# A change to a kernel

A Trainium2 kernel in raw Bass. Each change is traced through the code before it is run; then its result is given, and at the end why.

## The inputs

The reference program's inputs, by name, type and shape:

~~~text
L0_attn_x: float32 [2, 1024, 512]
L0_attn_Wq: float32 [512, 512]
L0_attn_Wk: float32 [128, 512]
L0_attn_Wv: float32 [128, 512]
L0_attn_memory: float32 [128, 128]
L0_attn_memory_norm: float32 [128, 1]
L0_attn_memory_weight: float32 [1]
L0_ffn_gate_w: float32 [512, 8]
L0_ffn_w0: float32 [8, 512, 1024]
L0_ffn_w1: float32 [8, 512, 1024]
L0_ffn_wo: float32 [8, 1024, 512]
L0_ffn_decoder_segment_ids: int32 [4, 512]
L0_ffn_decoder_positions: int32 [4, 512]
L0_c: float32 [2, 512]
L0_wmod: float32 [512, 3072]
~~~

## The kernel

This version passes the check below. Parts that the changes do not touch are left out, as marked.

~~~python
from contextlib import ExitStack
import concourse.bass as bass
from concourse import mybir
F32 = mybir.dt.float32
BF16 = mybir.dt.bfloat16
F32R = mybir.dt.float32r
I32 = mybir.dt.int32
ALU = mybir.AluOpType
ACT = mybir.ActivationFunctionType
AX = mybir.AxisListType.X
P = 128
BATCH, SEQ, D = 2, 1024, 512
TILES = BATCH * SEQ // P
TPB = SEQ // P
KD = D // P
NQ, NH, DH = 4, 8, 16
KV = NH * DH
GROUPS = BATCH * NH
# ... lines 19 to 21 left out
CHUNK = 512
STEPS = (SEQ // CHUNK) * TPB
EXPERTS, HIDDEN = 8, 1024
KH = HIDDEN // P
SLOT_TILES = 2 * TILES + EXPERTS - 1
EPS = 1e-5
# ... lines 28 to 34 left out
    def done(self, instruction):
        instruction.then_inc(self.semaphore, 1)
        self.count += 1
    def sync(self):
        self.engine.wait_ge(self.semaphore, self.base + self.count)
class Core:
    def __init__(self, nc, stack):
        self.nc, self.stack = nc, stack
        self.psum = stack.enter_context(nc.psum_tensor("psum", [P, 8, 512], F32))
    def sb(self, name, shape, dtype=F32):
        return self.stack.enter_context(self.nc.sbuf_tensor(name, shape, dtype))
    def place_arena(self):
        self.base = -(-self.nc.sbuf_base // 64) * 64
        self.arena = self.place("arena", 0, [ARENA])
    def place(self, name, word, shape, dtype=F32):
        return self.nc.alloc_sbuf_tensor_at(name, [P] + shape, dtype, offset=self.base + 4 * word)
    def sem(self, name):
        return self.stack.enter_context(self.nc.semaphore(name))
    def at(self, word, shape, dtype=F32):
        n = 1
        for s in shape:
            n *= s
        words = n if dtype is not BF16 else n // 2
        assert word + words <= ARENA
        view = self.arena[:, word:word + words]
        if dtype is not F32:
            view = view.bitcast(dtype)
        if len(shape) > 1:
            names = "abcd"[:len(shape)]
            view = view.rearrange(f"p ({' '.join(names)}) -> p {' '.join(names)}",
                                  **dict(zip(names[1:], shape[1:])))
        return view
ARENA = 35072
AT_PARTS = 5120 + 2 * NQ * CHUNK
AT_KV = 16384
AT_Q = AT_KV + TILES * 2 * KV
AT_STAGE = AT_Q + TILES * D
AT_MOD = ARENA
AT_X = AT_MOD + BATCH * 6 * D
AT_GATE_ATT = AT_X + TILES * D
MATRIX = KD * HIDDEN
CUT = 2 * MATRIX + MATRIX // 2
AT_WO = 2 * 2 * CUT
# ... lines 78 to 84 stand in the diff
    w_high = core.place("wqkv_high", 3 * KD * D, [KD, WIDTH], F32R)
    hT = core.place("hT_parts", AT_STAGE + 1024, [2, 2, KD, P], F32R)
    LOW, HIGH = 0, 1
# ... lines 88 to 94 stand in the diff
    m.gate_mem = core.at(AT_STAGE + 4608, [BATCH, D])
    m.zeros = core.at(AT_STAGE + 5632, [D])
    silu_c = core.at(6 * KD * D + KD * WIDTH, [BATCH, KD, P])
    mod_tmp = core.at(AT_STAGE + 3072, [BATCH, D])
    ps_hT = core.psum[:, 0, :]
    ps_q = core.psum[:, 1, :]
    ps_kv = core.psum[:, 2, 0:2 * KV]
    ps_eluT = core.psum[:, 3, :]
    ps_mem = core.psum[:, 4:6, :].rearrange("p b (g n) -> p (b g) n", g=2)
    ps_mod = core.psum[:, 6:8, :]
    c_loaded, mw_loaded, consts_loaded, wqkv_loaded, memn_loaded = (
        core.sem(n) for n in ("c_loaded", "mw_loaded", "consts_loaded", "wqkv_loaded", "memn_loaded"))
    x_loaded = [core.sem(f"x_loaded{b}") for b in range(BATCH)]
    wmod_loaded = [core.sem(f"wmod_loaded{n}") for n in range(3)]
    wmod_b_loaded = core.sem("wmod_b_loaded")
    exp_c, exp_mw, silu_ready, mod_psum, mod_stored, mod_signed = (
        core.sem(n) for n in ("exp_c", "exp_mw", "silu_ready", "mod_psum", "mod_stored", "mod_signed"))
    var_ready, std_ready, h_ready, hT_psum, high_ready, low_ready, q_psum, kv_psum, q_stored, kv_stored = (
        core.sem(n) for n in ("var_ready", "std_ready", "h_ready", "hT_psum", "h_high_ready", "h_low_ready", "q_psum",
                              "kv_psum", "q_stored", "kv_stored"))
    min_ready, exp_ready, elu_ready, eluT_psum, eluT_ready, mem_psum, mem_used = (
        core.sem(n) for n in ("min_ready", "exp_ready", "elu_ready", "eluT_psum", "eluT_ready",
                              "mem_psum", "mem_used"))
# ... lines 118 to 124 stand in the diff
            sp.dma_start(m.c_cols[:, :], dram.c).then_inc(c_loaded, 16)
            sp.dma_start(m.mw[:, 0:1], dram.mw.partition_broadcast(P)).then_inc(mw_loaded, 16)
            sp.dma_start(m.consts[:, :], dram.consts).then_inc(consts_loaded, 16)
            xs = dram.x.rearrange("(i p) d -> p i d", p=P)
            wm = dram.wmod.rearrange("(k p) (n d) -> n p k d", p=P, n=6)
            sp.dma_start(wmod[:, SCALE_A], wm[SCALE_A]).then_inc(wmod_loaded[SCALE_A], 16)
# ... lines 131 to 143 stand in the diff
            sp.wait_ge(slots_zeroed, 16)
# ... lines 145 to 154 stand in the diff
            pool.drain()
            nc.gpsimd.tensor_scalar(sign, sign, -1.0, None, ALU.add)
            pool.drain()
            nc.gpsimd.tensor_tensor(g, g, sign, ALU.mult)
            pool.drain()
            nc.gpsimd.tensor_scalar(g, g, 0.25, None, ALU.max)
            pool.drain()
            nc.gpsimd.tensor_tensor(m.gate_b[:, :, :], g, sign, ALU.mult)
            pool.drain()
        @block.scalar
        def _(act):
            act.wait_ge(c_loaded, 16)
            nc.scalar.activation(m.c_exp[:, :], m.c_cols[:, :], ACT.Exp, scale=-1.0).then_inc(exp_c, 1)
            act.wait_ge(mw_loaded, 16)
            nc.scalar.activation(m.mw[:, 1:2], m.mw[:, 0:1], ACT.Exp, scale=-1.0).then_inc(exp_mw, 1)
            act.wait_ge(consts_loaded, 16)
            nc.scalar.copy(m.ident16[:, :], m.ident[:, :])
            def keep_modulation(pieces):
                for n in pieces:
                    for b in range(BATCH):
                        act.wait_ge(mod_psum, 2 * n + b + 1)
# ... lines 176 to 190 stand in the diff
                nc.scalar.copy(hT[:, u, HIGH], ps_hT.rearrange("p (k s) -> p k s", k=KD)).then_inc(high_ready, 1)
            def store_tile(i):
                act.wait_ge(q_psum, i + 1)
                nc.scalar.copy(m.q[:, i, :], ps_q).then_inc(q_stored, 1)
                act.wait_ge(kv_psum, i + 1)
                nc.scalar.copy(m.kv[:, i, :], ps_kv).then_inc(kv_stored, 1)
            def elu_exp(i):
                act.wait_ge(min_ready, i + 1)
                nc.scalar.activation(q_min, q_min, ACT.Exp).then_inc(exp_ready, 1)
# ... lines 200 to 206 stand in the diff
                store_tile(i)
                elu_turned(i - 1)
            keep_modulation((2,))
            turned_tile(0, 0)
# ... lines 211 to 220 stand in the diff
            elu_turned(TILES - 2)
            elu_exp(TILES - 1)
            elu_turned(TILES - 1)
        @block.vector
        def _(dve):
            own = Chain(dve, dve_own)
            dve.wait_ge(exp_c, 1)
            own.done(nc.vector.tensor_scalar(m.c_exp[:, :], m.c_exp[:, :], 1.0, None, ALU.add))
            own.sync()
            own.done(nc.vector.reciprocal(m.c_exp[:, :], m.c_exp[:, :]))
            own.sync()
            own.done(nc.vector.tensor_tensor(m.c_exp[:, :], m.c_exp[:, :], m.c_cols[:, :], ALU.mult))
            own.sync()
            nc.vector.tensor_copy(
                silu_c, m.c_exp[:, :].rearrange("p (k b) -> p b k", b=BATCH)[:, :, :, None]
                .to_broadcast([P, BATCH, KD, P])).then_inc(silu_ready, 1)
            dve.wait_ge(exp_mw, 1)
            own.done(nc.vector.tensor_scalar(m.mw[:, 1:2], m.mw[:, 1:2], 1.0, None, ALU.add))
            own.sync()
# ... lines 240 to 258 stand in the diff
                own.done(nc.vector.tensor_scalar(mod_tmp, g, 0.0, 2.0, ALU.is_ge, ALU.mult))
                own.sync()
                own.done(nc.vector.tensor_scalar(mod_tmp, mod_tmp, -1.0, None, ALU.add))
                own.done(nc.vector.scalar_tensor_tensor(g, g, -1.0, g, ALU.mult, ALU.max))
                own.sync()
                own.done(nc.vector.scalar_tensor_tensor(g, g, 0.25, mod_tmp, ALU.max, ALU.mult))
                own.sync()
                own.done(nc.vector.tensor_scalar(m.gate_mem[:, :, :], g, m.mw[:, 2:3], None, ALU.mult))
                own.done(nc.vector.tensor_scalar(m.gate_att[:, :, :], g, m.mw[:, 3:4], None, ALU.mult))
                own.sync()
            def normalise(i, u, own):
                wait(dve, hT_psum, i - 1)
                own.done(nc.vector.scalar_tensor_tensor(
                    h_tok[u], m.x[:, i, :], m.mean[:, bass.ds(i, 1)], m.mod[:, i // TPB, SCALE_A, :],
                    ALU.subtract, ALU.mult))
                own.sync()
                nc.vector.scalar_tensor_tensor(
                    h_tok[u], h_tok[u], m.rstd[:, bass.ds(i, 1)], m.mod[:, i // TPB, SHIFT_A, :],
                    ALU.mult, ALU.add).then_inc(h_ready, 1)
            def low_part(i, u):
# ... lines 279 to 294 stand in the diff
                own.sync()
                for g in range(NQ):
                    last = nc.vector.scalar_tensor_tensor(
                        mem_out[:, g * KV:(g + 1) * KV], ps_mem[:, g, 0:KV], m.mem_den[:, g:g + 1],
                        m.gate_mem[:, i // TPB, g * KV:(g + 1) * KV], ALU.mult, ALU.mult)
                last.then_inc(mem_used, 1)
                dve.wait_ge(mem_used, i + 1)
# ... lines 302 to 324 stand in the diff
                step(2 * j + 1, 1, in_loop)
# ... lines 326 to 335 stand in the diff
        def _(pe):
            pe.wait_ge(silu_ready, 1)
            def modulate(pieces):
                for n in pieces:
                    pe.wait_ge(wmod_loaded[order[n]], 16)
                    for b in range(BATCH):
                        wait(pe, mod_stored, 2 * (n - 1) + b + 1)
                        for k in range(KD):
# ... lines 344 to 356 stand in the diff
                for k in range(KD):
                    last = nc.tensor.transpose(ps_hT[:, k * P:(k + 1) * P], h_tok[u][:, k * P:(k + 1) * P],
                                               m.ident)
                last.then_inc(hT_psum, 1)
            def project(ps, u, columns, done):
                for k in range(KD):
                    for p, (h_part, w) in enumerate(((HIGH, w_high), (HIGH, w_low), (LOW, w_high))):
                        last = nc.tensor.matmul(ps, hT[:, u, h_part, k, :], w[:, k, columns],
                                                start=k + p == 0, stop=k == KD - 1 and p == 2)
                last.then_inc(done, 1)
            def project_q(i, u):
                pe.wait_ge(low_ready, i + 1)
                wait(pe, q_stored, i)
                project(ps_q, u, slice(0, D), q_psum)
            def project_kv(i, u):
                wait(pe, kv_stored, i)
                project(ps_kv, u, slice(D, WIDTH), kv_psum)
            def turn_elu(i):
                pe.wait_ge(elu_ready, i + 1)
                wait(pe, eluT_ready, i)
                for g in range(NQ):
                    last = nc.tensor.transpose(ps_eluT[:, g * P:(g + 1) * P], elu[:, g * P:(g + 1) * P], m.ident)
                last.then_inc(eluT_psum, 1)
            def remember(i):
                pe.wait_ge(eluT_ready, i + 1)
                wait(pe, mem_used, i)
                for g in range(NQ):
                    last = nc.tensor.matmul(ps_mem[:, g, 0:KV + 1], eluT[:, g, :], memn[:, 0:KV + 1],
# ... lines 385 to 393 left out
            pe.wait_ge(consts_loaded, 16)
            turn_tile(0, 0)
            pe.wait_ge(memn_loaded, 16)
            turn_tile(1, 1)
            pe.wait_ge(w_low_ready, 1)
            project_q(0, 0)
            project_kv(0, 0)
            turn_tile(2, 0)
# ... lines 402 to 411 stand in the diff
            project_kv(TILES - 1, 1)
            turn_elu(TILES - 2)
# ... lines 414 to 429 stand in the diff
    k = m.kv[:, bass.ds(b * TPB, TPB), bass.ds(h * DH, DH)]
    qp = m.q_parts.rearrange("p t g (j d) -> p t g j d", j=PARTS)
    kp = m.k_parts.rearrange("p t (j d) -> p t j d", j=PARTS)
    nc.gpsimd.tensor_copy(qp[:, :, :, 0, :], q)
    nc.gpsimd.tensor_copy(kp[:, :, 0, :], k)
    pool.drain()
    nc.gpsimd.tensor_tensor(m.rest, q, qp[:, :, :, 0, :], ALU.subtract)
    nc.gpsimd.tensor_tensor(m.rest_k, k, kp[:, :, 0, :], ALU.subtract)
# ... lines 438 to 445 left out
    nc.gpsimd.tensor_tensor(qp[:, :, :, 5, :], m.rest, qp[:, :, :, 3, :], ALU.subtract)
    nc.gpsimd.tensor_tensor(kp[:, :, 2, :], m.rest_k, kp[:, :, 1, :], ALU.subtract)
# ... lines 448 to 450 left out
def attention_order(now, ahead, behind):
    if not now and ahead:
        events = [("turn", 0), ("turn", 1)]
        for head in range(NQ):
            if head < NQ - 1:
# ... lines 456 to 472 left out
    for k in range(STEPS):
        for n in range(NQ + 1):
            if n == NQ and (k or behind):
                events.append(("out", k - 1))
            peak(peaks_in_step.get(k, (1, 1, 1, 1, 0))[n])
            if n < NQ:
                events.append(("score", NQ * k + n))
# ... lines 480 to 484 left out
def attend(nc, core, m, dram):
    q_parts, k_parts = m.q_parts, m.k_parts
    qT = core.at(0, [2, NQ, SEQ], BF16)
    kT = core.at(4096, [2, SEQ], BF16)
    probs = [core.at(5120 + 2048 * u, [NQ, CHUNK]) for u in range(2)]
    values = core.at(12288, [TPB, 32])
# ... lines 491 to 494 left out
    peak_parts = core.at(13152, [4, SHIFT, NQ], BF16)
    shift_T = core.at(13184, [CHUNK], BF16)
    denom = core.at(13440, [4, NQ])
# ... lines 498 to 504 left out
    (in_turn_bank, out_of_turn_bank, peak_psum, peak_used, peak_found, shift_ready,
     shift_loaded, score_psum, exp_done, out_done, values_ready, out_stored, given, taken, kT_ones,
     dve_own) = (
        core.sem(n) for n in (
# ... lines 509 to 526 left out
    with nc.Block() as block:
        @block.sync
        def _(sp):
            def load_shift(n, par, c, passed):
                sp.wait_ge(out_of_turn_bank, passed)
                sp.dma_start(qT[ROWS:ROWS + SHIFT, par, :, c * CHUNK:(c + 1) * CHUNK],
                             shift_T[0:SHIFT * NQ, :]).then_inc(shift_loaded, 16)
# ... lines 534 to 543 left out
        def _(pool):
            def split(n):
                lead_in = isinstance(n, int) and n == 1
                pool.wait_ge(in_turn_bank, turns_before(n - 2) + turn_place(not lead_in, True, NQ))
                pool.wait_ge(kT_ones, 3)
                split_group(nc, pool, m, n)
            def stage_values(n):
# ... lines 551 to 553 left out
                nc.gpsimd.tensor_copy(values[:, :, 0:DH],
                                      m.kv[:, bass.ds(b * TPB, TPB), bass.ds(h * DH + KV, DH)]).then_inc(values_ready, 1)
            def find_shift(n, c, passed):
# ... lines 557 to 560 left out
                nc.gpsimd.tensor_tensor(minus_peak, no_peak, peak, ALU.subtract)
# ... lines 562 to 564 left out
                nc.gpsimd.tensor_tensor(left, whole, part[0], ALU.subtract)
# ... lines 566 to 568 left out
                nc.gpsimd.tensor_tensor(part[2], left, part[1], ALU.subtract).then_inc(shift_ready, 1)
# ... lines 570 to 578 left out
            def add_output(g, c):
# ... lines 580 to 582 left out
                tiles = bass.ds(b * TPB + 4 * c, 4)
                part, into = (v[:, tiles, :].rearrange("p t (h w) -> p t h w", h=NQ)[:, :, :, bass.ds(h * DH, DH)]
                              for v in (m.q, m.x))
                gate = m.gate_att[:, b, :].rearrange("p (h w) -> p h w", h=NQ)[:, :, bass.ds(h * DH, DH)]
                nc.gpsimd.tensor_tensor(part, part, gate[:, None].to_broadcast([P, 4, NQ, DH]), ALU.mult)
                pool.drain()
                nc.gpsimd.tensor_tensor(into, into, part, ALU.add)
# ... lines 590 to 607 left out
        def _(pe):
# ... lines 609 to 613 left out
            def turn(g, now, ahead, behind):
# ... lines 615 to 617 left out
                for what, n in attention_order(now, ahead, behind):
                    if what == "turn":
# ... lines 620 to 622 left out
                        for t in range(TPB):
# ... lines 624 to 627 left out
                    elif what == "shift":
                        into_turn_bank(before, g, takes if before == "give" else passed)
                        pe.wait_ge(shift_ready, 2 * g + (2 if n else 3))
                        for t in range(4):
                            last = nc.tensor.transpose(ps_turn16[0:SHIFT * NQ, t * P:(t + 1) * P],
# ... lines 633 to 646 left out
                    elif what == "score":
                        k, head = n // NQ, n % NQ
                        c, t = k // TPB, k % TPB
# ... lines 650 to 652 left out
                        if n % (NQ * TPB) == 0:
# ... lines 654 to 659 left out
                    elif what == "out":
                        c, t = n // TPB, n % TPB
# ... lines 662 to 665 left out
                        pe.wait_ge(exp_done, UNITS * g + NQ * (n + 1))
                        for head in range(NQ):
                            last = nc.tensor.matmul(ps_out[32 * head:32 * head + 32, :], values[:, t, :],
                                                    probs[n % 2][:, head, :], start=t == 0, stop=t == TPB - 1)
# ... lines 670 to 681 left out
        def _(act):
            def turn(g, *parts):
                passed = turns_before(g)
                par = (g + 1) % 2
                for what, n in attention_order(*parts):
                    if what == "turn":
                        if n != 1:
                            act.wait_ge(in_turn_bank, passed + 1)
                            target = kT[0:ROWS, par, :] if n == 0 else qT[0:ROWS, par, n - 1, :]
                            nc.scalar.copy(target, ps_turn16[0:ROWS, :]).then_inc(out_of_turn_bank, 1)
                        passed = passed + 1
                    elif what == "shift":
                        act.wait_ge(in_turn_bank, passed + 1)
                        wait(act, shift_loaded, 16 * (2 * g + (1 if n else 2)))
                        nc.scalar.copy(shift_T[0:SHIFT * NQ, :], ps_turn16[0:SHIFT * NQ, 0:CHUNK]).then_inc(out_of_turn_bank, 1)
                        passed = passed + 1
                    elif what == "score":
                        k, head = n // NQ, n % NQ
# ... lines 700 to 704 left out
                    elif what == "out" and n in (TPB - 1, -1):
                        act.wait_ge(out_done, STEPS * g + n + 1 + FREE)
                        wait(act, given, 2 * g + n // TPB)
                        nc.scalar.copy(out_T, ps_out).then_inc(out_stored, 1)
# ... lines 709 to 711 left out
        def _(dve):
            def turn(g, *parts):
# ... lines 714 to 716 left out
                for what, n in attention_order(*parts):
# ... lines 718 to 731 left out
                    elif what == "give":
                        dve.wait_ge(given, 2 * g + n + 1)
                        o = ps_turn.rearrange("p (t h w) -> p t h w", t=4, h=NQ)
                        own.done(nc.vector.reciprocal(denom, o[:, :, :, DH]))
# ... lines 736 to 738 left out
                        target = m.q[:, bass.ds(b * TPB + 4 * c, 4), :].rearrange(
                            "p t (h w) -> p t h w", h=NQ)[:, :, :, bass.ds(h * DH, DH)]
                        nc.vector.tensor_tensor(target, o[:, :, :, 0:DH],
                                                denom[:, :, :, None].to_broadcast([P, 4, NQ, DH]),
                                                ALU.mult).then_inc(taken, 1)
# ... lines 744 to 752 left out
def route(nc, core, m, dram):
    RING = 4
    h_tok = [core.at(AT_STAGE + 3584 + 512 * u, [D]) for u in range(RING)]
    hT = [core.at(AT_STAGE + 1024 + 512 * u, [KD, P]) for u in range(2)]
    ps_hT = [core.psum[:, n, :] for n in (0, 6)]
    ps_across = [core.psum[0:EXPERTS, n, 0:2 * P] for n in (1, 3)]
    across = [core.at(AT_STAGE + 5632 + 2 * P * u, [2 * P])[0:EXPERTS] for u in range(2)]
# ... lines 760 to 762 left out
    lg, pick1, pick2, masked, base = (core.at(AT_STAGE + 2048 + 128 * n, [TILES, EXPERTS]) for n in range(5))
    chosen = core.at(AT_STAGE + 2688, [TILES + 1, EXPERTS])
    top1, top2, slot_f, expo = (core.at(AT_STAGE + 2848 + 16 * n, [TILES]) for n in range(4))
    over = core.at(AT_STAGE + 2912, [EXPERTS, 16])
    lower = core.at(AT_STAGE + 3040, [EXPERTS, EXPERTS])
    counts, starts_f = (core.at(AT_STAGE + 3104 + 8 * n, [EXPERTS]) for n in range(2))
    tile_ge = core.at(AT_STAGE + 3120, [SLOT_TILES, EXPERTS - 1])
    tile_f = core.at(AT_STAGE + 3120 + SLOT_TILES * 7, [SLOT_TILES])
    (var_ready, std_ready, h_ready, h_kept, hT_psum, hT_ready, across_psum, across_ready, logit_psum, logit_used, diff_ready,
     exp_ready, chosen_ready, ranked, scattered, x1_kept, dve_own) = (
        core.sem(n) for n in ("var_ready_b", "std_ready_b", "h_ready_b", "h_kept", "hT_psum_b",
                              "hT_ready_b", "across_psum", "across_ready", "logit_psum", "logit_used", "diff_ready", "exp_ready_b",
                              "chosen_ready", "ranked", "scattered", "x1_kept", "dve_own_c"))
    with nc.Block() as block:
# ... lines 777 to 788 left out
                    nc.gpsimd.indirect_dma_start(
                        out=dram.slots_x,
                        out_offset=bass.IndirectOffsetOnAxis(ap=m.slots[:, j, i:i + 1], axis=0),
                        in_=m.q[:, i, :], in_offset=None).then_inc(scattered, 16)
            pool.wait_ge(scattered, 16 * 2 * TILES)
        @block.vector
        def _(dve):
            own = Chain(dve, dve_own)
# ... lines 797 to 804 stand in the diff
            own.sync()
            def normalise(j, own):
                i = RING * j
                for u in range(RING):
                    wait(dve, hT_psum, i + u - RING + 1)
                    wait(dve, h_kept, i + u - RING + 1)
                    own.done(nc.vector.scalar_tensor_tensor(
                        h_tok[u], m.x[:, i + u, :], m.mean[:, bass.ds(i + u, 1)],
                        m.mod[:, (i + u) // TPB, SCALE_B, :], ALU.subtract, ALU.mult))
# ... lines 814 to 816 left out
            def finish(j, u, own):
                i = RING * j
                dve.wait_ge(dve_own, own.base + own.count - (0 if u == RING - 1 else 1))
                nc.vector.scalar_tensor_tensor(
                    h_tok[u], h_tok[u], m.rstd[:, bass.ds(i + u, 1)], m.mod[:, (i + u) // TPB, SHIFT_B, :],
                    ALU.mult, ALU.add).then_inc(h_ready, 1)
# ... lines 823 to 834 left out
            def pick(source, best, one_hot):
# ... lines 836 to 839 left out
                own.done(nc.vector.tensor_tensor(one_hot, one_hot, m.falling[:, None, :].to_broadcast(R), ALU.mult))
# ... lines 841 to 846 left out
            own.done(nc.vector.scalar_tensor_tensor(masked, pick1, -3e38, lg, ALU.mult, ALU.add))
            own.sync()
            pick(masked, top2, pick2)
            nc.vector.tensor_tensor(expo, top2, top1, ALU.subtract).then_inc(diff_ready, 1)
            own.done(nc.vector.memset(chosen[:, TILES, :], 0.0))
            nc.vector.tensor_tensor(chosen[:, 0:TILES, :], pick1, pick2, ALU.add).then_inc(chosen_ready, 1)
            dve.wait_ge(exp_ready, 1)
            own.done(nc.vector.tensor_scalar(top1, expo, 1.0, None, ALU.add))
            own.sync()
            own.done(nc.vector.reciprocal(m.choice[:, 0, :], top1))
            own.sync()
            own.done(nc.vector.tensor_tensor(m.choice[:, 1, :], m.choice[:, 0, :], expo, ALU.mult))
# ... lines 859 to 864 left out
            own.done(nc.vector.tensor_reduce(counts, over, AX, ALU.add))
            own.sync()
            own.done(nc.vector.tensor_tensor(lower, counts[:, None, :].to_broadcast([P, EXPERTS, EXPERTS]),
                                             m.below, ALU.mult))
            own.sync()
            own.done(nc.vector.tensor_reduce(starts_f, lower, AX, ALU.add))
# ... lines 871 to 876 left out
            own.done(nc.vector.tensor_reduce(tile_f, tile_ge, AX, ALU.add))
            own.sync()
            own.done(nc.vector.tensor_copy(m.tile_expert[:, :], tile_f))
            own.done(nc.vector.tensor_scalar(starts_f, starts_f, float(P), None, ALU.mult))
            own.sync()
            own.done(nc.vector.tensor_tensor(base, ps_rank[:, 0:TILES, :], starts_f[:, None, :].to_broadcast(R), ALU.add))
            own.sync()
            for j, one_hot in enumerate((pick1, pick2)):
                own.done(nc.vector.tensor_tensor(masked, one_hot, base, ALU.mult))
                own.sync()
                own.done(nc.vector.tensor_reduce(slot_f, masked, AX, ALU.add))
# ... lines 888 to 892 left out
        def _(act):
            act.wait_ge(var_ready, 1)
            nc.scalar.activation(m.std[:, :], m.var[:, :], ACT.Sqrt).then_inc(std_ready, 1)
            def turned(i, u):
                act.wait_ge(hT_psum, i + 1)
                wait(act, across_psum, i - 1)
                nc.scalar.copy(hT[u], ps_hT[u].rearrange("p (k s) -> p k s", k=KD)).then_inc(hT_ready, 1)
            def keep(i, u):
                act.wait_ge(h_ready, i + 1)
                nc.scalar.copy(m.q[:, i, :], h_tok[u]).then_inc(h_kept, 1)
            def across_kept(n, bank):
                act.wait_ge(across_psum, 2 * n + 2)
                wait(act, logit_psum, n - 1)
                nc.scalar.copy(across[bank], ps_across[bank]).then_inc(across_ready, 1)
# ... lines 907 to 922 left out
        def _(pe):
            pe.wait_ge(m.gate_loaded, 16)
            def turn_tile(i, u):
                pe.wait_ge(h_ready, i + 1)
                wait(pe, hT_ready, i - 1)
                for k in range(KD):
                    last = nc.tensor.transpose(ps_hT[u % 2][:, k * P:(k + 1) * P], h_tok[u][:, k * P:(k + 1) * P], m.ident)
                last.then_inc(hT_psum, 1)
            def logits(i, u, n):
# ... lines 932 to 934 left out
                for k in range(KD):
                    last = nc.tensor.matmul(ps_across[u // 2][:, u % 2 * P:(u % 2 + 1) * P], m.gate[:, k, :],
                                            hT[u % 2][:, k, :], start=k == 0, stop=k == KD - 1)
# ... lines 938 to 971 left out
        at, words = piece
# ... lines 973 to 978 left out
def cut_weights(nc, pool, m, e, pieces, ready):
    for at, words in pieces:
# ... lines 981 to 984 left out
        nc.gpsimd.tensor_tensor(low, raw, high, ALU.subtract)
    pool.drain().then_inc(ready, 1)
def experts(nc, core, m, dram):
    x_rows = core.place("x_rows", AT_ROWS, [2, D])
    hidden = core.place("hidden", AT_ROWS + 2 * D, [2, CHUNK])
    y_rows = core.place("y_rows", AT_ROWS + 2048, [D])
    hiddenT = core.place("hiddenT", AT_ROWS + 2560, [4, P])
    hiddenT_parts = core.place("hiddenT_parts", AT_ROWS + 3072, [2, 4, P], F32R)
    xT = core.place("xT_parts", AT_ROWS + 4096, [2, 2, KD, P], F32R)
# ... lines 994 to 999 left out
    x_loaded = [core.sem(f"x_rows_loaded{u}") for u in range(2)]
    wo_dma = [core.sem(f"wo_dma{u}") for u in range(2)]
    y_out, first_low_ready, half_ready = (core.sem(n) for n in ("y_out", "first_low_ready", "half_ready"))
    (wo_ready, xT_psum, high_ready, low_ready, gate_psum, up_psum, silu_ready, hidden_ready, hT_psum, hT_ready,
     y_psum, y_ready) = (
        core.sem(n) for n in ("wo_ready", "xT_psum", "high_ready", "low_ready", "gate_psum", "up_psum", "silu_ready_m",
# ... lines 1006 to 1009 left out
    with nc.Block() as block:
        @block.sync
        def _(sp):
# ... lines 1013 to 1025 left out
            for e in range(2, EXPERTS):
                tiles = sp.value_load(m.starts[0:1, e - 1:e], min_val=0, max_val=SLOT_TILES)
                sp.wait_ge(up_psum, 2 * tiles + 1)
                load_weights(sp, m, dram, e, (W0, W1))
                sp.wait_ge(y_psum, tiles + 1)
# ... lines 1031 to 1040 left out
        def _(pe):
            def turn_rows(r, u, j):
                pe.wait_ge(x_loaded[u], 16 * (j + 1))
                wait(pe, low_ready, r)
                for k in range(KD):
# ... lines 1046 to 1052 left out
            def widen(r, u, c, buffer):
                wait(pe, hidden_ready, 2 * r - 1 + c)
                for ps, n, psum_sem in ((ps_gate[c], 0, gate_psum), (ps_up[c], 1, up_psum)):
                    for k in range(KD):
                        for p, (x_part, w_part) in enumerate(((HIGH, HIGH), (HIGH, LOW), (LOW, HIGH))):
                            at = w_part * CUT + (n * KD + k) * HIDDEN + c * CHUNK
                            last = nc.tensor.matmul(ps, xT[:, u, x_part, k, :],
                                                    parts[:, buffer, at:at + CHUNK],
                                                    start=k + p == 0, stop=k == KD - 1 and p == 2)
# ... lines 1062 to 1115 left out
        def _(act):
            def load_rows(r, u):
                act.dma_start(x_rows[:, u], slots_x[r]).then_inc(x_loaded[u], 16)
            def turned_rows(r, u, more=True):
                act.wait_ge(xT_psum, r + 1)
                wait(act, up_psum, 2 * (r - 1) + 1 if not isinstance(r, int) or r > 1 else 0)
                nc.scalar.copy(xT[:, u, HIGH], ps_xT.rearrange("p (k s) -> p k s", k=KD)).then_inc(high_ready, 1)
# ... lines 1123 to 1127 left out
            def turned_hidden(r, c):
# ... lines 1129 to 1131 left out
                nc.scalar.copy(target, ps_hT[c].rearrange("p (k s) -> p k s", k=4)).then_inc(hT_ready, 1)
            def store(r):
                act.wait_ge(y_psum, r + 2)
                wait(act, y_out, 16 * r)
                nc.scalar.copy(y_rows[:, :], ps_y).then_inc(y_ready, 1)
# ... lines 1137 to 1164 left out
        def _(dve):
            def low_part(r, u):
                dve.wait_ge(high_ready, r + 1)
                nc.vector.tensor_tensor(xT[:, u, LOW], ps_xT.rearrange("p (k s) -> p k s", k=KD), xT[:, u, HIGH],
                                        ALU.subtract).then_inc(low_ready, 1)
            def first_low(r):
                dve.wait_ge(hT_ready, 2 * r + 1)
                nc.vector.tensor_tensor(hiddenT_parts[:, LOW], ps_hT[0].rearrange("p (k s) -> p k s", k=4),
                                        hiddenT_parts[:, HIGH], ALU.subtract).then_inc(first_low_ready, 1)
            def widened(r):
                for c in range(2):
                    dve.wait_ge(silu_ready, 2 * r + c + 1)
                    dve.wait_ge(up_psum, 2 * r + c + 2)
                    nc.vector.tensor_tensor(hidden[:, c], hidden[:, c], ps_up[c], ALU.mult).then_inc(hidden_ready, 1)
# ... lines 1179 to 1192 left out
def combine(nc, core, m, dram):
    RING = 4
    rows = core.at(0, [RING, 2, D])
    gathered = [core.sem(f"gathered{n}") for n in range(RING)]
    scaled, combined, stored, dve_own = (core.sem(n) for n in ("scaled", "combined", "stored", "dve_own_d"))
    QUARTER = TILES // 4
    x1_loaded = [core.sem(f"x1_loaded{n}") for n in range(4)]
    out = dram.out.rearrange("(i p) d -> p i d", p=P)
    with nc.Block() as block:
        @block.gpsimd
        def _(pool):
            for i in range(TILES):
                wait(pool, combined, i - RING + 1)
                for j in range(2):
                    nc.gpsimd.indirect_dma_start(
                        out=rows[:, i % RING, j, :], out_offset=None, in_=dram.slots_y,
# ... lines 1209 to 1211 left out
        def _(act):
            for i in range(TILES):
                act.wait_ge(gathered[i % RING], 32 * (i // RING + 1))
                row = rows[:, i % RING, 0, :]
                nc.scalar.activation(row, row, ACT.Copy, scale=m.choice[:, 0, i:i + 1]).then_inc(scaled, 1)
        @block.vector
        def _(dve):
            for i in range(TILES):
                own = Chain(dve, dve_own, 2 * i)
                first, second = rows[:, i % RING, 0, :], rows[:, i % RING, 1, :]
                dve.wait_ge(scaled, i + 1)
                own.done(nc.vector.scalar_tensor_tensor(first, second, m.choice[:, 1, i:i + 1], first,
                                                        ALU.mult, ALU.add))
                own.sync()
                own.done(nc.vector.tensor_tensor(first, first, m.gate_b[:, i // TPB, :], ALU.mult))
# ... lines 1227 to 1229 left out
                nc.vector.tensor_tensor(m.x[:, i, :], m.x[:, i, :], first, ALU.add).then_inc(combined, 1)
        @block.sync
        def _(sp):
            x1 = dram.x1.rearrange("(i p) d -> p i d", p=P)
            for n in range(4):
                tiles = slice(n * QUARTER, (n + 1) * QUARTER)
                sp.dma_start(m.x[:, tiles, :], x1[:, tiles, :]).then_inc(x1_loaded[n], 16)
# ... lines 1237 to 1249 left out
def build(nc, dram):
    with ExitStack() as stack:
        core, m = Core(nc, stack), Names()
        width = 3 * P + EXPERTS + 16 + EXPERTS * EXPERTS + SLOT_TILES
        m.consts = core.sb("consts", [P, width])
        m.ident, m.before, m.ones = (m.consts[:, n * P:(n + 1) * P] for n in range(3))
        at = 3 * P
# ... lines 1257 to 1261 left out
        m.gate_b = core.sb("gate_b", [P, BATCH, D])
        m.gate = core.sb("gate", [P, KD, EXPERTS])
        m.c_cols = core.sb("c_cols", [P, KD * BATCH])
        m.c_exp = core.sb("c_exp", [P, KD * BATCH])
        m.mw = core.sb("mw", [P, 4])
        m.mem_den = core.sb("mem_den", [P, NQ])
        m.stats = core.sb("stats", [P, TILES, 6])
        m.mean, m.var, m.std, m.rstd = (core.sb(n, [P, TILES]) for n in ("mean", "var", "std", "rstd"))
# ... lines 1270 to 1273 left out
        m.gate_loaded, m.slots_ready = core.sem("gate_loaded"), core.sem("slots_ready")
        m.ready_to_turn = core.sem("ready_to_turn")
        m.w_dma = [core.sem(f"w_dma{u}") for u in range(2)]
        m.weights_ready = core.sem("weights_ready")
        core.place_arena()
        m.mod = core.place("mod", AT_MOD, [BATCH, 6, D])
        m.x = core.place("x_tokens", AT_X, [TILES, D])
        m.gate_att = core.place("gate_att", AT_GATE_ATT, [BATCH, D])
        m.w_raw = [core.place(f"w_raw{u}", 2 * u * CUT, [CUT]) for u in range(2)]
        m.w_parts = core.place("w_parts", 0, [2, 2, CUT], F32R)
        m.wo = core.place("wo_half", AT_WO, [2, KH // 2, D])
        m.q = core.at(AT_Q, [TILES, D])
        m.kv = core.at(AT_KV, [TILES, 2 * KV])
        m.q_parts = core.at(AT_PARTS, [TPB, NQ, ROWS], BF16)
        m.k_parts = core.at(AT_PARTS + 1536, [TPB, ROWS], BF16)
        m.rest = core.at(AT_PARTS + 1920, [TPB, NQ, DH])
        m.rest_k = core.at(AT_PARTS + 2432, [TPB, DH])
# ... lines 1291 to 1295 left out
def kernel(**inputs):
# ... lines 1297 to 1300 left out
    c = a["c"].T.reshape(KD, P, BATCH).transpose(1, 0, 2).reshape(P, KD * BATCH)
    memn = np.concatenate([a["attn_memory"], a["attn_memory_norm"], a["attn_memory_norm"]], 1)
    arrays = {
        "x": a["attn_x"].reshape(BATCH * SEQ, D),
        "wqkv": np.concatenate([a["attn_Wq"].T, a["attn_Wk"].T, a["attn_Wv"].T], 1),
        "memn": memn, "mw": a["attn_memory_weight"], "gate": a["ffn_gate_w"],
        "w0": a["ffn_w0"], "w1": a["ffn_w1"], "wo": a["ffn_wo"], "c": c, "wmod": a["wmod"],
        "consts": constants(),
    }
    arrays = {k: np.ascontiguousarray(v) for k, v in arrays.items()}
    nc = bacc.Bacc("TRN2", target_bir_lowering=False, num_devices=1)
    dram = Names()
    for name, v in arrays.items():
# ... lines 1314 to 1319 stand in the diff
    result = run_bass_kernel_spmd(nc, [{"in_" + k: v for k, v in arrays.items()}], core_ids=[0])
    return result.results[0]["out"].reshape(BATCH, SEQ, D)
~~~

## The check

Each version is built for the chip and then run in the instruction-level simulator with its race detector on. The run must end, and the outputs must be finite and agree with the reference within bounds. A version can fail by a data race, a semaphore race, a deadlock, NaN or inf, wrong values, a read of memory that it has not written, or a refusal by the build. The simulator fills memory that was never written with NaN and refuses most reads of bytes that still belong to an earlier tile. The race detector takes semaphore waits and drains, with what follows from them, as order. Queue order serves between TensorE's matmuls and transposes, except in the row-tile case below; on another engine it does not order a compute instruction's write after an earlier compute instruction's read, whatever the distance. It also counts as data races, when nothing orders them, two engines on one PSUM bank and 32-partition quadrant, reads included; two matmuls from different row tiles of one tiling mode into one bank and quadrant; and two Pool instructions in which different Q7 cores both read or both write the same 16 partitions, the cores being counted from each operand's start partition. A wait on an engine's compute instruction covers its earlier compute instructions. Most reads of SBUF or PSUM bytes last written under another tensor's name are refused, padding included.

## Change 1, to the kernel above

~~~diff
--- before.py
+++ after.py
@@ -78,7 +78,8 @@
 AT_ROWS = AT_WO + MATRIX
 def modulate_and_project(nc, core, m, dram):
     wmod = core.at(0, [3, KD, D])
-    wmod_b = core.at(0, [6, KD, D // 2])
+    wmod_b = core.at(0, [3, KD, D])
+    rows_b = core.place("rows_b", AT_PARTS, [D])
     WIDTH = D + 2 * KV
     wqkv = core.at(6 * KD * D, [KD, WIDTH])
     w_low = core.place("wqkv_low", 6 * KD * D, [KD, WIDTH], F32R)
@@ -88,7 +89,6 @@
     memn = core.at(AT_STAGE + 6144, [KV + 2])
     h_tok = [core.at(AT_STAGE + 512 * u, [D]) for u in range(2)]
     q_min = core.at(AT_PARTS + 2560, [D])
-    q_max = core.place("q_max", AT_GATE_ATT + BATCH * D, [D])[:, :]
     elu = core.at(AT_STAGE + 3072, [D])
     eluT = core.at(AT_STAGE + 3584, [NQ, P])
     mem_out = core.at(AT_STAGE + 4096, [D])
@@ -118,7 +118,8 @@
     dve_own, zeros_set, slots_zeroed, w_high_ready, w_low_ready = (
         core.sem(n) for n in ("dve_own_a", "zeros_set", "slots_zeroed", "w_high_ready", "w_low_ready"))
     order = [SCALE_A, SHIFT_A, GATE_A]
-    HALF = D // 2
+    rows_psum, rows_ready, rows_kept = (core.sem(n) for n in ("rows_psum", "rows_ready", "rows_kept"))
+    b_spread = [core.sem(f"b_spread{b}") for b in range(BATCH)]
     with nc.Block() as block:
         @block.sync
         def _(sp):
@@ -131,13 +132,19 @@
             sp.dma_start(m.x[:, 0:TPB, :], xs[:, 0:TPB, :]).then_inc(x_loaded[0], 16)
             sp.dma_start(wmod[:, SHIFT_A], wm[SHIFT_A]).then_inc(wmod_loaded[SHIFT_A], 16)
             sp.dma_start(wmod[:, GATE_A], wm[GATE_A]).then_inc(wmod_loaded[GATE_A], 16)
+            sp.dma_start(wqkv, dram.wqkv.rearrange("(k p) n -> p k n", p=P)).then_inc(wqkv_loaded, 16)
             sp.dma_start(m.x[:, TPB:TILES, :], xs[:, TPB:TILES, :]).then_inc(x_loaded[1], 16)
-            sp.dma_start(wqkv, dram.wqkv.rearrange("(k p) n -> p k n", p=P)).then_inc(wqkv_loaded, 16)
             sp.dma_start(memn, dram.memn).then_inc(memn_loaded, 16)
             sp.wait_ge(mod_psum, 2 * len(order))
-            for t in range(6):
-                sp.dma_start(wmod_b[:, t], wm[3 + t // 2][:, :, t % 2 * HALF:(t % 2 + 1) * HALF]).then_inc(wmod_b_loaded, 16)
+            for t in range(3):
+                sp.dma_start(wmod_b[:, t], wm[3 + t]).then_inc(wmod_b_loaded, 16)
             sp.dma_start(m.gate[:, :, :], dram.gate.rearrange("(k p) e -> p k e", p=P)).then_inc(m.gate_loaded, 16)
+            sp.wait_ge(rows_ready, 3)
+            for t in range(3):
+                sp.dma_start(dram.mod_b[:, t, :], rows_b[32 * t:32 * t + BATCH, :]).then_inc(rows_kept, 16)
+            sp.wait_ge(rows_kept, 3 * 16)
+            for b in range(BATCH):
+                sp.dma_start(m.mod[:, b, 3:6, :], dram.mod_b[b].partition_broadcast(P)).then_inc(b_spread[b], 16)
             sp.wait_ge(zeros_set, 1)
             sp.dma_start(dram.slots_x.rearrange("(r p) d -> p r d", p=P),
                          m.zeros[:, None, :].to_broadcast([P, SLOT_TILES, D])).then_inc(slots_zeroed, 16)
@@ -145,10 +152,12 @@
         @block.gpsimd
         def _(pool):
             nc.gpsimd.memset(m.zeros, 0.0).then_inc(zeros_set, 1)
+            pool.wait_ge(rows_kept, 3 * 16)
             pool.wait_ge(q_stored, TPB)
             pool.wait_ge(kv_stored, TPB)
             split_group(nc, pool, m, 0)
-            pool.wait_ge(mod_stored, 2 * 3 + 2 * 6)
+            for b in range(BATCH):
+                pool.wait_ge(b_spread[b], 16)
             scale, g, sign = m.mod[:, :, SCALE_B, :], m.mod[:, :, GATE_B, :], core.at(0, [BATCH, D])
             nc.gpsimd.tensor_scalar(scale, scale, 1.0, None, ALU.add)
             nc.gpsimd.tensor_scalar(sign, g, 0.0, 2.0, ALU.is_ge, ALU.mult)
@@ -176,15 +185,20 @@
                         one = 1.0 if order[n] == SCALE_A else 0.0
                         nc.scalar.activation(m.mod[:, b, order[n], :], ps_mod[:, b, :], ACT.Copy,
                                              bias=one).then_inc(mod_stored, 1)
-            def keep_half(t, b):
-                act.wait_ge(mod_psum, 6 + 2 * t + b + 1)
-                halves = m.mod[:, b].rearrange("p n (h w) -> p (n h) w", h=2)
-                nc.scalar.copy(halves[:, 6 + t, :], ps_mod[:, b, 0:HALF]).then_inc(mod_stored, 1)
-            keep_modulation((0, 1))
+            def keep_rows():
+                act.wait_ge(rows_psum, 1)
+                for t in range(3):
+                    rows = slice(32 * t, 32 * t + BATCH)
+                    nc.scalar.copy(rows_b[rows, :], ps_mod[rows, 0, :]).then_inc(rows_ready, 1)
+            def find_std(b):
+                tiles = slice(b * TPB, (b + 1) * TPB)
+                act.wait_ge(var_ready, b + 1)
+                nc.scalar.activation(m.std[:, tiles], m.var[:, tiles], ACT.Sqrt).then_inc(std_ready, 1)
+            keep_modulation((0,))
+            find_std(0)
+            keep_modulation((1,))
             act.wait_ge(wqkv_loaded, 16)
             nc.scalar.copy(w_high[:, :, :], wqkv).then_inc(w_high_ready, 1)
-            act.wait_ge(var_ready, 1)
-            nc.scalar.activation(m.std[:, :], m.var[:, :], ACT.Sqrt).then_inc(std_ready, 1)
             def turned_tile(i, u):
                 act.wait_ge(hT_psum, i + 1)
                 wait(act, kv_psum, i - 1)
@@ -200,7 +214,8 @@
             def elu_turned(i):
                 act.wait_ge(eluT_psum, i + 1)
                 wait(act, mem_psum, i)
-                nc.scalar.copy(eluT, ps_eluT.rearrange("p (k s) -> p k s", k=NQ)).then_inc(eluT_ready, 1)
+                nc.scalar.activation(eluT, ps_eluT.rearrange("p (k s) -> p k s", k=NQ), ACT.Copy,
+                                     bias=-1.0).then_inc(eluT_ready, 1)
             def step(i, u):
                 turned_tile(i + 1, 1 - u)
                 elu_exp(i - 1)
@@ -211,10 +226,11 @@
             turned_tile(1, 1)
             store_tile(0)
             step(1, 1)
+            find_std(1)
+            keep_rows()
             with act.Fori(1, TILES // 2 - 1) as j:
                 for u in range(2):
                     step(2 * j + u, u)
-                    keep_half(j - 1, u)
             step(TILES - 2, 0)
             elu_exp(TILES - 2)
             store_tile(TILES - 1)
@@ -240,19 +256,21 @@
             own.done(nc.vector.reciprocal(m.mw[:, 2:3], m.mw[:, 1:2]))
             own.sync()
             own.done(nc.vector.tensor_scalar(m.mw[:, 3:4], m.mw[:, 2:3], -1.0, 1.0, ALU.mult, ALU.add))
-            for b in range(BATCH):
+            def statistics(b):
                 dve.wait_ge(x_loaded[b], 16)
                 for i in range(b * TPB, (b + 1) * TPB):
                     own.done(nc.vector.bn_stats(m.stats[:, i, :], m.x[:, i, :]))
-            own.sync()
-            mean_and_variance(nc, own, m)
-            own.sync()
-            nc.vector.tensor_scalar(m.var[:, :], m.var[:, :], EPS, None, ALU.add).then_inc(var_ready, 1)
-            dve.wait_ge(std_ready, 1)
-            own.done(nc.vector.reciprocal(m.rstd[:, :], m.std[:, :]))
-            dve.wait_ge(w_high_ready, 1)
-            nc.vector.tensor_tensor(w_low[:, :, :], wqkv, w_high[:, :, :], ALU.subtract).then_inc(w_low_ready, 1)
-            own.sync()
+                own.sync()
+                tiles = slice(b * TPB, (b + 1) * TPB)
+                mean_and_variance(nc, own, m, tiles)
+                nc.vector.tensor_scalar(m.var[:, tiles], m.var[:, tiles], EPS, None, ALU.add).then_inc(var_ready, 1)
+            def invert(b):
+                tiles = slice(b * TPB, (b + 1) * TPB)
+                dve.wait_ge(std_ready, b + 1)
+                own.done(nc.vector.reciprocal(m.rstd[:, tiles], m.std[:, tiles]))
+                own.sync()
+            statistics(0)
+            invert(0)
             def find_gates():
                 dve.wait_ge(mod_stored, 2 * len(order))
                 g = m.mod[:, :, GATE_A, :]
@@ -279,16 +297,14 @@
                 dve.wait_ge(high_ready, i + 1)
                 nc.vector.tensor_tensor(hT[:, u, LOW], ps_hT.rearrange("p (k s) -> p k s", k=KD), hT[:, u, HIGH],
                                         ALU.subtract).then_inc(low_ready, 1)
-            def elu_parts(i, own):
+            def elu_min(i):
                 dve.wait_ge(q_stored, i + 1)
                 wait(dve, elu_ready, i)
                 nc.vector.tensor_scalar(q_min, m.q[:, i, :], 0.0, None, ALU.min).then_inc(min_ready, 1)
-                own.done(nc.vector.tensor_scalar(q_max, m.q[:, i, :], 0.0, -1.0, ALU.max, ALU.add))
-            def elu_sum(i, own):
+            def elu_sum(i):
                 dve.wait_ge(exp_ready, i + 1)
                 wait(dve, eluT_psum, i)
-                own.sync()
-                nc.vector.tensor_tensor(elu, q_max, q_min, ALU.add).then_inc(elu_ready, 1)
+                nc.vector.scalar_tensor_tensor(elu, m.q[:, i, :], 0.0, q_min, ALU.max, ALU.add).then_inc(elu_ready, 1)
             def add_memory(i, own):
                 dve.wait_ge(mem_psum, i + 1)
                 own.done(nc.vector.reciprocal(m.mem_den[:, :], ps_mem[:, :, KV]))
@@ -302,23 +318,27 @@
                 own.done(nc.vector.tensor_tensor(m.x[:, i, :], m.x[:, i, :], mem_out, ALU.add))
                 own.sync()
             def step(i, u, own):
-                elu_parts(i - 1, own)
+                elu_min(i - 1)
                 normalise(i + 2, u, own)
                 low_part(i + 1, 1 - u)
-                elu_sum(i - 1, own)
+                elu_sum(i - 1)
                 add_memory(i - 2, own)
             dve.wait_ge(mod_stored, 4)
             normalise(0, 0, own)
             normalise(1, 1, own)
+            dve.wait_ge(w_high_ready, 1)
+            nc.vector.tensor_tensor(w_low[:, :, :], wqkv, w_high[:, :, :], ALU.subtract).then_inc(w_low_ready, 1)
             low_part(0, 0)
             normalise(2, 0, own)
             low_part(1, 1)
-            find_gates()
-            elu_parts(0, own)
+            elu_min(0)
             normalise(3, 1, own)
             low_part(2, 0)
-            elu_sum(0, own)
-            per_step = 4
+            elu_sum(0)
+            find_gates()
+            statistics(1)
+            invert(1)
+            per_step = 3
             with dve.Fori(1, TILES // 2 - 1) as j:
                 in_loop = Chain(dve, dve_own, own.count + (j - 1) * (2 * per_step))
                 step(2 * j, 0, in_loop)
@@ -326,10 +346,10 @@
                 assert in_loop.count == 2 * per_step
             own.count += (TILES - 4) * per_step
             for i in range(TILES - 2, TILES + 1):
-                elu_parts(i - 1, own)
+                elu_min(i - 1)
                 if i == TILES - 2:
                     low_part(TILES - 1, 1)
-                elu_sum(i - 1, own)
+                elu_sum(i - 1)
                 add_memory(i - 2, own)
             add_memory(TILES - 1, own)
         @block.tensor
@@ -344,13 +364,14 @@
                             last = nc.tensor.matmul(ps_mod[:, b, :], silu_c[:, b, k, :],
                                                     wmod[:, order[n], k, :], start=k == 0, stop=k == KD - 1)
                         last.then_inc(mod_psum, 1)
-            def modulate_half(t, b):
-                pe.wait_ge(wmod_b_loaded, 6 * 16)
-                pe.wait_ge(mod_stored, 6 + 2 * (t - 1) + b + 1)
+            def modulate_rows():
+                pe.wait_ge(wmod_b_loaded, 3 * 16)
+                pe.wait_ge(mod_stored, 2 * len(order))
                 for k in range(KD):
-                    last = nc.tensor.matmul(ps_mod[:, b, 0:HALF], silu_c[:, b, k, :], wmod_b[:, t, k, :],
-                                            start=k == 0, stop=k == KD - 1)
-                last.then_inc(mod_psum, 1)
+                    for t in range(3):
+                        last = nc.tensor.matmul(ps_mod[32 * t:32 * t + BATCH, 0, :], m.c_exp[:, BATCH * k:BATCH * (k + 1)],
+                                                wmod_b[:, t, k, :], start=k == 0, stop=k == KD - 1)
+                last.then_inc(rows_psum, 1)
             def turn_tile(i, u):
                 pe.wait_ge(h_ready, i + 1)
                 wait(pe, low_ready, i)
@@ -402,10 +423,10 @@
             project_q(1, 1)
             project_kv(1, 1)
             turn_elu(0)
+            modulate_rows()
             with pe.Fori(1, TILES // 2 - 1) as j:
                 for u in range(2):
                     step(2 * j + u, u)
-                    modulate_half(j - 1, u)
             step(TILES - 2, 0)
             project_q(TILES - 1, 1)
             remember(TILES - 3)
@@ -414,16 +435,18 @@
             remember(TILES - 2)
             turn_elu(TILES - 1)
             remember(TILES - 1)
-def mean_and_variance(nc, own, m):
-    even, odd = m.stats[:, :, 1], m.stats[:, :, 4]
-    own.done(nc.vector.tensor_tensor(m.mean[:, :], even, odd, ALU.add))
-    own.done(nc.vector.tensor_tensor(m.var[:, :], even, odd, ALU.subtract))
-    own.done(nc.vector.tensor_tensor(m.std[:, :], m.stats[:, :, 2], m.stats[:, :, 5], ALU.add))
+def mean_and_variance(nc, own, m, tiles):
+    even, odd = m.stats[:, tiles, 1], m.stats[:, tiles, 4]
+    mean, var, spread = m.mean[:, tiles], m.var[:, tiles], m.std[:, tiles]
+    own.done(nc.vector.tensor_tensor(mean, even, odd, ALU.add))
+    own.done(nc.vector.tensor_tensor(var, even, odd, ALU.subtract))
+    own.done(nc.vector.tensor_tensor(spread, m.stats[:, tiles, 2], m.stats[:, tiles, 5], ALU.add))
     own.sync()
-    own.done(nc.vector.tensor_scalar(m.mean[:, :], m.mean[:, :], 0.5, None, ALU.mult))
-    own.done(nc.vector.scalar_tensor_tensor(m.var[:, :], m.var[:, :], 0.25, m.var[:, :], ALU.mult, ALU.mult))
+    own.done(nc.vector.tensor_scalar(mean, mean, 0.5, None, ALU.mult))
+    own.done(nc.vector.scalar_tensor_tensor(var, var, 0.25, var, ALU.mult, ALU.mult))
     own.sync()
-    own.done(nc.vector.scalar_tensor_tensor(m.var[:, :], m.std[:, :], 1.0 / D, m.var[:, :], ALU.mult, ALU.add))
+    own.done(nc.vector.scalar_tensor_tensor(var, spread, 1.0 / D, var, ALU.mult, ALU.add))
+    own.sync()
 def split_group(nc, pool, m, n):
     b, h = n // NH, n % NH
     q = m.q[:, bass.ds(b * TPB, TPB), :].rearrange("p t (g w) -> p t g w", g=NQ)[:, :, :, bass.ds(h * DH, DH)]
@@ -797,8 +820,7 @@
             for i in range(TILES):
                 own.done(nc.vector.bn_stats(m.stats[:, i, :], m.x[:, i, :]))
             own.sync()
-            mean_and_variance(nc, own, m)
-            own.sync()
+            mean_and_variance(nc, own, m, slice(0, TILES))
             nc.vector.tensor_scalar(m.var[:, :], m.var[:, :], EPS, None, ALU.add).then_inc(var_ready, 1)
             dve.wait_ge(std_ready, 1)
             own.done(nc.vector.reciprocal(m.rstd[:, :], m.std[:, :]))
@@ -1314,6 +1336,7 @@
         dram.__dict__[name] = nc.dram_tensor("in_" + name, v.shape, F32, kind="ExternalInput").ap()
     dram.slots_x = nc.dram_tensor("slots_x", (SLOT_TILES * P, D), F32, kind="Internal").ap()
     dram.slots_y = nc.dram_tensor("slots_y", (SLOT_TILES * P, D), F32, kind="Internal").ap()
+    dram.mod_b = nc.dram_tensor("mod_b", (BATCH, 3, D), F32, kind="Internal").ap()
     dram.x1 = nc.dram_tensor("x1", (BATCH * SEQ, D), F32, kind="Internal").ap()
     dram.out = nc.dram_tensor("out", (BATCH * SEQ, D), F32, kind="ExternalOutput").ap()
     build(nc, dram)
~~~

### Trace

1. Hunks in order.
- `wmod_b` becomes `[3, KD, D]` at arena word 0; new tensor `rows_b` is placed at `AT_PARTS`, `[D]`.
- `q_max` is removed.
- New semaphores `rows_psum`, `rows_ready`, `rows_kept`, `b_spread[b]`.
- SP: `wqkv` load moves ahead of `x_loaded[1]`; three `wmod_b` loads; `rows_b` goes to `dram.mod_b`, then is broadcast into `m.mod[:, b, 3:6, :]`; the zeroing of `slots_x` now follows these.
- Pool: waits `rows_kept` 48 before `split_group`; waits `b_spread` instead of `mod_stored` 18.
- ACT: `keep_rows` (bank 6 to `rows_b`), `find_std(b)` per batch.
- ACT: `elu_turned` gains `bias=-1.0`; `find_std(1)` and `keep_rows()` precede the loop.
- DVE: `statistics(b)`, `invert(b)`; `elu_min`, `elu_sum`; `w_low` moves; `per_step = 3`.
- PE: `modulate_rows` into bank 6, partitions 0, 32, 64.
- `mean_and_variance` takes `tiles` and ends with a sync; `route` adapted; `dram.mod_b` added.

2. Addresses. `AT_PARTS` = 5120 + 2·4·512 = 9216. `rows_b` covers words 9216 to 9727. `wmod` and `wmod_b` cover 0 to 6143. `w_high` starts at 3·4·512 = 6144 and holds 4·768 = 3072 words, ending at 9215. `wqkv`/`w_low` cover 12288 to 15359, `silu_c` 15360 to 16383. `q_min` starts at 9216 + 2560 = 11776. `m.q_parts` is 8·4·ROWS bf16 and `k_parts` begins 1536 words on, so `q_parts` covers 9216 to at most 10751. `rows_b` overlaps only `q_parts` among these.

3. Does `split_group` overwrite `rows_b` while it is in use? Pool waits `rows_kept` 48 first. Three DMAs add 16 each, so 48 means all three have finished reading; they were issued after `rows_ready` 3, the three ACT writes. The overwrite is ordered. Each DMA reads partitions 32t, 32t+1, all 512 columns, exactly what ACT wrote under the name `rows_b`. `q_parts` parts 0 and 5 are visibly written before use; the lines for the other parts are left out.

4. `modulate_rows`. `wmod_b` loads follow `mod_psum` 6, the end of all reads of `wmod`. PE waits for 48, the full count. `mod_stored` 6 covers ACT's last reads of banks 6 and 7. The stationary operand is `c_exp[:, 2k:2k+2]`; the earlier `rearrange("p (k b) -> p b k")` confirms layout (k b), so output row b is batch b. `c_exp` is final: the last DVE write is synced before the copy that raises `silu_ready`, which PE waits on first. Three groups are interleaved in one bank: k=0 issues `start` for t=0,1,2. The Trainium skill, "PSUM — Partial Sum Buffer", states that a first matmul clears the bits only on the quadrants it writes and that groups in different quadrants of one bank are independent. Quadrants 0, 1, 2 are disjoint, so k=1..3 accumulate correctly. Output starts 0, 32, 64 are legal column tiles, N=512 fills one bank, and all use the full 128 rows, so no row-tile conflict arises. Matmuls complete in order, so `rows_psum` on the last covers all twelve.

5. Round trip. `mod_b[:, t, :]` is [2, 512], matching the source. The broadcast reads follow `rows_kept` 48. `wm[3 + t]` lands in `m.mod[:, b, 3 + t]`, the same mapping as halves 6+t before. Each batch has its own semaphore, waited at 16. Is anyone else on `m.mod` slots 3 to 5? DVE touches `SCALE_A`, `SHIFT_A`, `GATE_A`, which index `wmod` of three entries, so slots 0 to 2; disjoint bytes.

6. Removed wait `mod_stored` 18 on Pool also protected `sign = core.at(0, ...)`, which overwrites `wmod_b`. Now: PE reads, `rows_psum`, ACT copies, `rows_ready`, DMA, `rows_kept`, Pool. The order survives. The old `modulate_half` read `silu_c` late; nothing does now.

7. `own` counts. Before: `step` had `q_max` (1), `normalise` (1), `add_memory` (reciprocal and final add, 2) = 4. Now 3, matching `per_step`. Loop j=1..6, two steps: 36 = (16−4)·3. Trip j=1 base is `own.count`, j=6 base +30, end +36. After the loop i=14,15,16 use the updated count.

8. Statistics. `statistics(0)` writes `m.std[:, 0:8]` as spread, reads it, syncs, raises `var_ready` 1; ACT then overwrites it with the root; `invert(0)` waits `std_ready` 1 and syncs. Batch 1 uses counts 2 on columns 8 to 15. First use of tile 8: `normalise(i+2)` at i=6, in the loop, after `invert(1)`. `bn_stats` on x tiles 8 to 15 is synced before `add_memory` writes them. ACT has Exp and Sqrt alternating; the Trainium skill, "ScalarE: Activation LUTs", says a missing table gives silent garbage but that the back end places a load before each activation needing one.

9. Elu. Old: max(q,0) − 1 + exp(min(q,0)). New: max(q,0) + exp(min), with −1 added at evacuation of the transpose; elementwise, so equal up to rounding. A Copy with a float bias computes scale·in + bias. `elu_sum(i)` reads `m.q[:, i]`, covered by `q_stored` i+1 in `elu_min`; `q_min` by `exp_ready`. `elu_min(i)` rewrites `q_min` after `elu_ready` i. The dropped `own.sync()` guarded only `q_max`. Both SBUF inputs start at partition 0. Pool only reads `m.q` here.

10. `find_gates` moved after `elu_sum(0)`. `mod_tmp` and `elu` share `AT_STAGE + 3072`; `mod_tmp` is `[2, 512]`, so it covers 3072 to 4095: `elu` and also `eluT` at 3584. New DVE order:
`elu_sum(0)` writes `elu`, raises `elu_ready` 1;
`find_gates()` waits only `mod_stored` 6, long met, then `tensor_scalar(mod_tmp, g, 0.0, 2.0, ...)`.
PE `turn_elu(0)` waits `elu_ready` 1 and reads `elu`. Does DVE wait on `eluT_psum` 1 before writing `mod_tmp`? `elu_sum(0)` waits `eluT_psum` 0; the wait for 1 comes in `elu_sum(1)`, inside the loop. So the write of `mod_tmp` is unordered with PE's read of `elu`, and also with DVE's own write in `elu_sum(0)`, which no sync follows. ACT `elu_turned(0)` writes `eluT` while `find_gates` writes and reads the second half. Before the change `find_gates` finished, synced, ahead of `elu_parts(0)`. Both views are of `arena`, so no name refusal intervenes. This is an unordered write and read on every schedule; without the detector, tile 0's elu could be ±1 signs or torn.

11. Deadlock before that point? PE `turn_tile(0)` needs `h_ready` 1; DVE needs `std_ready` 1 and `mod_stored` 4. ACT: piece 0, `find_std(0)`, piece 1, `w_high`, piece 2. `var_ready` 1 needs only x batch 0. PE's waits on `mod_stored` for piece 2 are at most 4. `w_low` precedes `low_part(0)`, and needs `w_high_ready`, independent of it. No cycle. `w_low` overwrites `wqkv` after ACT's read.

12. Later: ACT `find_std(1)` waits `var_ready` 2, after `elu_sum(0)`, whose `exp_ready` 1 comes from `step(1, 1)`, earlier on ACT. `keep_rows` waits PE after `turn_elu(0)`, needing `elu_ready` 1 and loads gated by `mod_psum` 6. SP's zeroing waits on `rows_ready` 3 only. These all resolve.

13. Weighing. Counts, addresses and PSUM groups close. The one certain fault is step 10: `mod_tmp` written over `elu` and `eluT` with no wait on `eluT_psum` or `eluT_ready`. A build refusal of the two-column matmul or the DRAM broadcast is possible but shown by no line. The forecast is a data race in the first block, ahead of any wrong values.

Verdict before the run: it fails with a data race (chance of passing: 3 in 100).

### Result

The version failed with a data race.

~~~text
RaceCondition: Single-core race (core 0)
WRITE(arena_49) without proper synchronization with prior op WRITE(arena_49) which is DVE instruction #37, but this WRITE is only synchronized with DVE instructions through #34.
Prior Instruction I-339 : DVE TensorScalarPtr wait:S[exp_ready]>=1 out=[dt.float32@arena_49_set+31744:[[35072, 128], [1, 512]]] in=[dt.float32@arena_49_set+20480:[[35072, 128], [1, 512]], 0, dt.float32@arena_49_set+11776:[[35072, 128], [1, 512]]] op0=AluOpType.max reverse0=False op1=AluOpType.add reverse1=False apply_transpose=False is_tensor_scalar_addr=False is_scalar_tensor_tensor=True is_tensor_tensor_scan=False negate_second_output=False  update:S[elu_ready]++1
Current Instruction I-341 : DVE TensorScalarPtr wait:S[mod_stored]>=6 out=[dt.float32@arena_49_set+31744:[[35072, 128], [1, 1024]]] in=[dt.float32@mod_50_set+1024:[[6144, 128], [3072, 2], [1, 512]], 0, 2] op0=AluOpType.is_ge reverse0=False op1=AluOpType.mult reverse1=False apply_transpose=False is_tensor_scalar_addr=False is_scalar_tensor_tensor=False is_tensor_tensor_scan=False negate_second_output=False  update:S[dve_own_a]++1
~~~

## Trying a fix

Step 10 found this. I-339 is `elu_sum(0)` writing `elu` at 31744; I-341 is the first `mod_tmp` write of `find_gates()`, 1024 words from 31744. One repair is to finish `find_gates()` before tile 0's elu work, as the version before the change did.

~~~diff
--- before.py
+++ after.py
@@ -332,9 +332,9 @@
             normalise(2, 0, own)
             low_part(1, 1)
+            find_gates()
             elu_min(0)
             normalise(3, 1, own)
             low_part(2, 0)
             elu_sum(0)
-            find_gates()
             statistics(1)
             invert(1)
~~~

`find_gates()` ends with `own.sync()`, so all uses of `mod_tmp` precede `elu_sum(0)`, and PE and ACT reach `elu` and `eluT` only after `elu_ready`. Its wait for `mod_stored` 6 is met before ACT's first `turned_tile`, so no deadlock arises. The chain total before the loop is unchanged. The remaining risk is a hidden fault in the interleaved three-quadrant matmuls or the round trip through `dram.mod_b`; both look closed. Chance of passing: 86 in 100.

The patched version passed the check.

The run confirms that finishing `find_gates()` before `elu_min(0)` removes the fault; the patched version was not run on a chip. The patch cures it: the closing `own.sync()` orders `mod_tmp` before `elu`, and `elu_ready` orders TensorE and ScalarE behind it. It gives up one part of the change, the place of `find_gates()` behind `elu_sum(0)`. The other place to mend is the `mod_tmp` line, with scratch words clear of `elu` and `eluT`.

## Why change 1 failed

The deciding rule comes from the message: a write after a write to the same bytes on VectorE needs a wait or an explicit drain as well. ScalarE raises `mod_stored` to 6 before its first `turned_tile`, ahead of `elu_sum(0)`, so that wait gives no order behind `elu_sum(0)`. The write of `elu` raises `elu_ready` and not `dve_own`, and no wait for `elu_ready` 1 or for a later instruction stands between the two writes. An `own.sync()` put there would not help: it would wait only for #34, the last counted instruction, in `normalise(3, 1, own)`. Before the change, `find_gates()` ran and synced ahead of `elu_parts(0, own)`, so `mod_tmp` was finished with before `elu` was written.

A chip could be harmed (not run): `turn_elu(0)` waits only for `elu_ready` on its data and can read `elu` while or after VectorE overwrites it, and the Trainium skill, "Trainium Architecture — The Big Picture", calls unsynchronised access by two engines a real hazard.

The trace in hindsight. Step 10 decided it: it found the overlap and named the reported pair, the write "which no sync follows", though it ranked TensorE's read first. The TensorE read and the `eluT` overlap were not reported, and the patched version orders both. Two clauses are false, without effect on the verdict: in step 12 the zeroing of `slots_x` follows the waits on `rows_kept` 48 and `zeros_set` 1 as well as `rows_ready` 3, and in step 11 `var_ready` 1 also lies behind VectorE's earlier waits on `exp_c` and `exp_mw`. Step 3 rested on left-out lines of `split_group`, step 7 on the left-out constructor of `Chain`, and step 13 left the build's acceptance open. The patched version keeps the lines that these steps weighed, which settles them for the build and simulator only.

To carry over. When a call is moved later in an engine's stream, list the address ranges of its scratch views and find which other views alias them and are now live. Each such overlap needs an order behind the earlier writer and every reader. One wait may give both, as a wait for a reader that itself waited for the writer does.
